# A change to a kernel

A Trainium2 kernel in Tile. Each change is traced through the code before it is run; then its result is given, and at the end why.

## The inputs

From the reference program:

~~~python
kernel_name = 'mk_conv_seq_d2_conv_nchw512_101b3e'
~~~

The reference program's inputs, by name, type and shape:

~~~text
x: float32 [8, 512, 32, 32]
L0_conv_gn_w: float32 [512]
L0_conv_gn_b: float32 [512]
L0_conv_qkv_w: float32 [1536, 512]
L0_conv_qkv_b: float32 [1536]
L0_conv_proj_w: float32 [512, 512]
L0_conv_proj_b: float32 [512]
L1_conv_wq: float32 [512, 512]
L1_conv_wk: float32 [512, 512]
L1_conv_wv: float32 [512, 512]
L1_conv_wo: float32 [512, 512]
L1_conv_ln_w: float32 [512]
L1_conv_ln_b: float32 [512]
~~~

## The kernel

This version passes the check below. Parts that the changes do not touch are left out, as marked.

~~~python
from contextlib import ExitStack
import concourse.bass as bass
import concourse.tile as tile
from concourse import mybir
from concourse.bass import ts
from concourse.masks import make_identity, make_lower_triangular
from concourse._compat import with_exitstack
F32 = mybir.dt.float32
BF16 = mybir.dt.bfloat16
I32 = mybir.dt.int32
AF = mybir.ActivationFunctionType
ALU = mybir.AluOpType
AX = mybir.AxisListType
PSUM = bass.MemoryType.PSUM
DRAM = bass.MemoryType.DRAM
P = 128
B = 8
C = 512
N = 1024
CT = C // P
NB = N // P
NH = 2
HALF = N // NH
HEADS = 8
HD = 64
NPAIR = HEADS // 2
GROUP = 16
TOP = 256
RT = TOP // P
GN_EPS = 1e-5
LN_EPS = 1e-5
QK_SCALE = HD ** -0.5
SEL_SCALE = C ** -0.5
CLIP = 80.0
XT = 4
ET = mybir.EngineType
ORDERED = {ET.PE, ET.DVE, ET.Activation, ET.Pool}
F32_MAX = 3.4028234663852886e38
RSQRT_GUESS = 0x5F3759DF
SLOT = """
# ... lines 41 to 46 left out
BATCH = """
# ... lines 48 to 59 left out
END = """
# ... lines 61 to 92 left out
def in_order(text):
    steps = []
    for word in text.split():
        name = word.rstrip("+-")
        ahead = word.count("+") - word.count("-")
        kind = name.rstrip("0123456789")
        steps.append((kind, ahead, int(name[len(kind):] or 0)))
    return steps
@with_exitstack
def attention_then_topk_attention(
# ... lines 103 to 115 left out
    woT: bass.AP,
    ln_w: bass.AP,
    ln_b: bass.AP,
    out: bass.AP,
):
    nc = tc.nc
    const = ctx.enter_context(tc.tile_pool(name="const", bufs=1))
    dram = ctx.enter_context(tc.tile_pool(name="dram", bufs=1, space=DRAM))
    x1_dram = [dram.tile([P, CT, N], F32, tag=f"x1d{b}", name=f"x1d{b}") for b in range(B)]
    ident = const.tile([P, P], F32, tag="ident", name="ident")
    make_identity(nc, ident)
    def vector_of(src, cols, name):
        t = const.tile([P, cols], F32, tag=name, name=name)
        nc.scalar.dma_start(t, src)
        return t
    def rsqrt(pool, ve, cols, name):
        y = pool.tile([P, cols], F32, tag="rs_y", name=f"rs_y_{name}")
        h = pool.tile([P, cols], I32, tag="rs_h", name=f"rs_h_{name}")
        nc.vector.tensor_scalar(h, ve.bitcast(I32), 1, None, ALU.logical_shift_right)
        nc.vector.tensor_scalar(y.bitcast(I32), h, -1, RSQRT_GUESS, ALU.mult, ALU.add)
        t = pool.tile([P, cols], F32, tag="rs_t", name=f"rs_t_{name}")
        for three in (3.0, 12.0, 768.0):
            nc.vector.tensor_mul(t, y, y)
            nc.vector.tensor_mul(t, t, ve)
            nc.vector.scalar_tensor_tensor(y, t, three, y, ALU.subtract, ALU.mult)
        return y, -1.0 / 8192.0
    xp = ctx.enter_context(tc.tile_pool(name="xp", bufs=1))
    wide = ctx.enter_context(tc.tile_pool(name="wide", bufs=1))
    keep_pool = ctx.enter_context(tc.tile_pool(name="r1", bufs=2))
    x_dram = [dram.tile([N, C], F32, tag=f"sx{b}", name=f"sx{b}") for b in range(B)]
    v_dram = [dram.tile([N, C], F32, tag=f"sv{b}", name=f"sv{b}") for b in range(B)]
    a_dram = [dram.tile([TOP, C], F32, tag=f"sa{b}", name=f"sa{b}") for b in range(B)]
    lw = vector_of(ln_w, CT, "lw")
    lb = vector_of(ln_b, CT, "lb")
    before = const.tile([P, P], F32, tag="before", name="before")
    iota_f = const.tile([P, TOP], F32, tag="iota_f", name="iota_f")
    token = const.tile([P, NB, 2], BF16, tag="token", name="token")
    def constants():
        make_lower_triangular(nc, before, val=1.0, diag=False)
        nc.gpsimd.iota(
            iota_f, pattern=[[1, TOP]], base=0, channel_multiplier=0,
            allow_small_or_imprecise_dtypes=True,
        )
        part = const.tile([P, 2, NB], F32, tag="part", name="part")
        nc.gpsimd.iota(
            part[:, 0, :], pattern=[[0, NB]], base=0, channel_multiplier=1,
            allow_small_or_imprecise_dtypes=True,
        )
        nc.gpsimd.iota(
            part[:, 1, :], pattern=[[P, NB]], base=0, channel_multiplier=0,
            allow_small_or_imprecise_dtypes=True,
        )
        nc.vector.tensor_copy(token, part.rearrange("p k a -> p a k"))
    def load_x1(b):
        if b % 2:
            t = pools["x2"].tile([P, CT, N], F32, tag="x2", name=f"x1_{b}")
        else:
            t = xp.tile([P, CT, N], F32, tag="x1", name=f"x1_{b}")
        for c in range(CT):
            nc.sync.dma_start(t[:, c, :], x1_dram[b][:, c, :])
        x1[b] = t
    def load_layer1():
        t = wide.tile([P, CT, 3 * C], F32, tag="w3", name="w1")
        for i, (name, src) in enumerate((("q", wqT), ("k", wkT), ("vo", None))):
            w[name] = t[:, :, ts(i, C)]
        load_x1(0)
        for name, src in (("q", wqT), ("k", wkT)):
            nc.sync.dma_start(w[name], src.rearrange("(k p) o -> p k o", p=P))
    tiles, pools, x1, w = {}, {"r1": keep_pool}, {}, {}
    def bank(key):
        if key not in tiles:
            tiles[key] = pools["g"].tile(
                [P, C], F32, tag="g", name="b_" + "_".join(map(str, key))
            )
        return tiles[key]
    def get(pool, key, shape, tag, bufs, dtype=F32):
        if key not in tiles:
            name = "_".join(map(str, key))
            tiles[key] = pools[pool].tile(shape, dtype, tag=tag, name=name, bufs=bufs)
        return tiles[key]
    def row(b, j):
        pt = bank(("pt", b, j))
        for c in range(CT):
            nc.tensor.transpose(pt[:, ts(c, P)], x1[b][:, c, ts(j, P)], ident)
    def square(b, j):
        norm = get("r1", ("norm", b), [P, NB], "norm", 2)
        sq = keep_pool.tile([P, C], F32, tag="sq", name=f"sq_{b}_{j}", bufs=1)
        nc.scalar.activation(sq, tiles["pt", b, j], AF.Square, accum_out=norm[:, j : j + 1])
    def keep_row(b, j):
        nc.scalar.copy(get("r1", ("xT", b, j), [P, C], "xT", XT), tiles["pt", b, j])
    def put(b, j):
        nc.scalar.dma_start(x_dram[b][ts(j, P), :], tiles["xT", b, j])
    def finite(b, _):
        norm = tiles["norm", b]
        fin = keep_pool.tile([P, NB], F32, tag="fin", name=f"fin_{b}")
        nc.vector.tensor_scalar(fin, norm, 0.0, F32_MAX, ALU.max, ALU.min)
        col = get("r1", ("col", b), [P, NB], "col", 2)
        nc.vector.scalar_tensor_tensor(col, norm, F32_MAX, fin, ALU.is_le, ALU.mult)
    def spread_row(b, j):
        pi = bank(("pi", b, j))
        for i in range(NB // 2):
            nb = j * (NB // 2) + i
            nc.tensor.transpose(
                pi[:, ts(i, P)], tiles["col", b][:, nb : nb + 1].broadcast_to([P, P]), ident
            )
    def imp(b, j):
        t = get("rp", ("imp", b), [P, N], "imp", 1)
        nc.scalar.copy(t[:, ts(j, HALF)], tiles["pi", b, j])
    def count(b, j):
        cnt = get("r1", ("count", b), [P, 3, NB], "count", 2)
        imps = tiles["imp", b]
        mine = tiles["col", b][:, j : j + 1]
        lo, hi = j * P, (j + 1) * P
        junk = tiles.get("junk")
        if junk is None:
            junk = pools["rp"].tile([P, N], F32, tag="junk", name=f"junk_{b}_{j}", bufs=1)
        if lo:
            nc.vector.tensor_scalar(
                junk[:, :lo], imps[:, :lo], mine, None, ALU.is_ge, ALU.add,
                accum_out=cnt[:, 0, j : j + 1],
            )
        else:
            nc.vector.memset(cnt[:, 0, 0:1], 0.0)
        nc.vector.tensor_scalar(
            junk[:, lo:], imps[:, lo:], mine, None, ALU.is_gt, ALU.add,
            accum_out=cnt[:, 1, j : j + 1],
        )
        nc.vector.scalar_tensor_tensor(
            junk[:, lo:hi], imps[:, lo:hi], mine, before, ALU.is_equal, ALU.mult,
            accum_out=cnt[:, 2, j : j + 1],
        )
    def vo(b, j):
        pv = bank(("pv", b, j))
        for k in range(CT):
            nc.tensor.matmul(
                pv, x1[b][:, k, ts(j, P)], w["vo"][:, k, :],
                start=(k == 0), stop=(k == CT - 1),
            )
    def vkeep(b, j):
        if ("V", b) not in tiles:
            if b % 3:
                tiles["V", b] = pools["up"].tile([P, NB, C], F32, tag=f"V{b % 3}", name=f"V_{b}")
            else:
                tiles["V", b] = xp.tile([P, CT, N], F32, tag="x0", name=f"V_{b}").rearrange(
                    "p c (a n) -> p (c a) n", n=C
                )
        V = tiles["V", b]
        nc.scalar.copy(V[:, j, :], tiles["pv", b, j])
    def vput(b, j):
        nc.scalar.dma_start(v_dram[b][ts(j, P), :], tiles["V", b][:, j, :])
    def place(b, _):
        cnt = tiles["count", b]
        t = get("rp", ("place", b), [P, NB], "place", 2)
        nc.vector.tensor_add(t, cnt[:, 0, :], cnt[:, 1, :])
        nc.vector.tensor_add(t, t, cnt[:, 2, :])
        nc.vector.tensor_copy(get("rp", ("at", b), [P, NB], "at", 4, mybir.dt.uint32), t)
    def pick(b, j):
        for i in range(NB // 2):
            nb = j * (NB // 2) + i
            t = get("rp", ("pick", b, nb), [P, TOP], "pick", NB, BF16)
            nc.vector.tensor_scalar(
                t, iota_f, tiles["place", b][:, nb : nb + 1], None, ALU.is_equal
            )
    def holder(b, _):
        pn = bank(("pn", b))
        for rb in range(RT):
            for nb in range(NB):
                nc.tensor.matmul(
                    pn[:, ts(rb, 2)], tiles["pick", b, nb][:, ts(rb, P)], token[:, nb, :],
                    start=(nb == 0), stop=(nb == NB - 1),
                )
    def who(b, _):
        f = pools["rp"].tile([P, RT], F32, tag="who", name=f"who_{b}")
        pn = tiles["pn", b][:, : 2 * RT].rearrange("p (r k) -> p r k", k=2)
        nc.vector.tensor_reduce(f, pn, AX.X, ALU.add)
        nc.vector.tensor_copy(get("rp", ("who", b), [P, RT], "holder", 2, mybir.dt.uint32), f)
    def gather(name, pool, src):
        def step(b, _):
            t = get(pool, (name, b), [P, RT, C], name, 2)
            for rb in range(RT):
                nc.gpsimd.indirect_dma_start(
                    t[:, rb, :], None, src[b][:, :],
                    bass.IndirectOffsetOnAxis(
                        ap=tiles["who", b][:, rb : rb + 1], axis=0
                    ),
                    bounds_check=N - 1, oob_is_err=False,
                )
        return step
    def selt(b, j):
        pt = bank(("st", b, j)).rearrange("p (a n) -> p a n", n=TOP)
        for a in range(2):
            for rb in range(RT):
                nc.tensor.transpose(
                    pt[:, a, ts(rb, P)], tiles["sel", b][:, rb, ts(2 * j + a, P)], ident
                )
    def selk(b, j):
        t = get("mp", ("selT", b), [P, CT, TOP], "selT", 1)
        nc.scalar.copy(
            t[:, 2 * j : 2 * j + 2, :],
            tiles["st", b, j].rearrange("p (a n) -> p a n", n=TOP),
        )
    def qk(b, i):
        which, rb = divmod(i, RT)
        pp = bank(("pp", b, i))
        for k in range(CT):
            nc.tensor.matmul(
                pp, tiles["selT", b][:, k, ts(rb, P)], w["qk"[which]][:, k, :],
                start=(k == 0), stop=(k == CT - 1),
            )
    def stats(b, i):
        bs = pools["mp"].tile([P, 6], F32, tag="bs", name=f"lbs_{b}_{i}", bufs=4)
        nc.vector.bn_stats(bs, tiles["pp", b, i])
        mv = get("mp", ("mv", b, i), [P, 2], "mv", 6)
        nc.vector.bn_aggr(mv, bs)
        nc.vector.tensor_scalar_add(
            get("mp", ("ve", b, i), [P, 1], "ve", 6), mv[:, 1:2], LN_EPS
        )
    def root(b, i):
        nc.scalar.activation(
            get("mp", ("sd", b, i), [P, 1], "sd", 6), tiles["ve", b, i], AF.Sqrt
        )
    def normal(b, i):
        which, rb = divmod(i, RT)
        ve, y = tiles["ve", b, i], tiles["sd", b, i]
        nc.vector.reciprocal(y, y)
        t = pools["mp"].tile([P, 1], F32, tag="nt", name=f"nt_{b}_{i}", bufs=4)
# ... lines 342 to 344 left out
        nc.vector.tensor_mul(t, t, y)
        rows_ = get("mp", ("rows", b, which), [P, RT, C], "rows", 2)
        nc.vector.tensor_scalar(
            rows_[:, rb, :], tiles["pp", b, i], tiles["mv", b, i][:, 0:1], t,
            ALU.subtract, ALU.mult,
        )
    def normt(b, i):
        which, c2 = divmod(i, CT // 2)
        pt = bank(("nt", b, i)).rearrange("p (a n) -> p a n", n=TOP)
        for a in range(2):
            for rb in range(RT):
                nc.tensor.transpose(
                    pt[:, a, ts(rb, P)],
                    tiles["rows", b, which][:, rb, ts(2 * c2 + a, P)], ident,
                )
    def scale(b, i):
        which, c2 = divmod(i, CT // 2)
        pt = tiles["nt", b, i].rearrange("p (a n) -> p a n", n=TOP)
        t = get("mp", ("t", b, which), [P, CT, TOP], "t" + "qk"[which], 1)
        for a in range(2):
            c = 2 * c2 + a
            if which == 0:
                nc.scalar.activation(
                    t[:, c, :], pt[:, a, :], AF.Identity,
                    bias=lb[:, c : c + 1], scale=lw[:, c : c + 1],
                )
            else:
                nc.vector.tensor_scalar(
                    t[:, c, :], pt[:, a, :], lw[:, c : c + 1], lb[:, c : c + 1],
                    ALU.mult, ALU.add,
                )
    def score(b, rb):
        if ("sc", b) not in tiles:
            bank(("sc", b))
        psc = tiles["sc", b].rearrange("p (a n) -> p a n", n=TOP)
        for k in range(CT):
            nc.tensor.matmul(
                psc[:, rb, :], tiles["t", b, 0][:, k, ts(rb, P)], tiles["t", b, 1][:, k, :],
                start=(k == 0), stop=(k == CT - 1),
            )
    def clip(b, _):
        psc = tiles["sc", b].rearrange("p (a n) -> p a n", n=TOP)
        fin = pools["mp"].tile([P, RT, TOP], F32, tag="sfin", name=f"sfin_{b}", bufs=1)
        nc.vector.tensor_scalar(fin, psc, 0.0, 0.0, ALU.mult, ALU.is_equal)
        s = get("mp", ("s", b), [P, RT, TOP], "s", 1)
        nc.vector.tensor_scalar(s, psc, SEL_SCALE, CLIP, ALU.mult, ALU.min)
        nc.vector.scalar_tensor_tensor(s, s, -CLIP, fin, ALU.max, ALU.mult)
        nc.vector.tensor_reduce(
            get("mp", ("nm", b), [P, RT], "nm", 2), s, AX.X, ALU.max, negate=True
        )
    def exp(b, _):
        s, den = tiles["s", b], get("mp", ("den", b), [P, RT], "den", 2)
        for rb in range(RT):
            nc.scalar.activation(
                s[:, rb, :], s[:, rb, :], AF.Exp, bias=tiles["nm", b][:, rb : rb + 1],
                accum_out=den[:, rb : rb + 1],
            )
    def inv(b, _):
        nc.vector.reciprocal(tiles["den", b], tiles["den", b])
    def probt(b, _):
        pt = bank(("ppt", b)).rearrange("p (a n) -> p a n", n=TOP)
        for jb in range(RT):
            for rb in range(RT):
                nc.tensor.transpose(
                    pt[:, jb, ts(rb, P)], tiles["s", b][:, rb, ts(jb, P)], ident
                )
    def probk(b, _):
        nc.scalar.copy(
            get("mp", ("sT", b), [P, RT, TOP], "sT", 1),
            tiles["ppt", b].rearrange("p (a n) -> p a n", n=TOP),
        )
    def att(b, rb):
        pa = bank(("pa", b, rb))
        for jb in range(RT):
            nc.tensor.matmul(
                pa, tiles["sT", b][:, jb, ts(rb, P)], tiles["vs", b][:, jb, :],
                start=(jb == 0), stop=(jb == RT - 1),
            )
    def attk(b, rb):
        t = get("mp", ("att", b), [P, RT, C], "att", 1)
        nc.vector.tensor_scalar_mul(
            t[:, rb, :], tiles["pa", b, rb], tiles["den", b][:, rb : rb + 1]
        )
    def attput(b, _):
        nc.sync.dma_start(
            a_dram[b].rearrange("(r p) c -> p r c", p=P), tiles["att", b]
        )
    def fetch(b, j):
        nc.gpsimd.indirect_dma_start(
            tiles["V", b][:, j, :], None, a_dram[b][:, :],
            bass.IndirectOffsetOnAxis(ap=tiles["at", b][:, j : j + 1], axis=0),
            bounds_check=TOP - 1, oob_is_err=False,
        )
    def residual(b, i):
        ct, hf = divmod(i, NH)
        t = get("op", ("y", b, i), [P, HALF], "y", 6)
        nc.sync.dma_start(t, x1_dram[b][:, ct, ts(hf, HALF)])
    def back(b, i):
        ct, hf = divmod(i, NH)
        po = bank(("po", b, i))
        for j in range(HALF // P):
            nc.tensor.transpose(
                po[:, ts(j, P)],
                tiles["V", b][:, hf * (HALF // P) + j, ts(ct, P)], ident,
            )
    def add(b, i):
        ct, hf = divmod(i, NH)
        y = tiles["y", b, i]
        nc.vector.tensor_add(y, tiles["po", b, i], y)
        nc.sync.dma_start(out[b, ts(ct, P), ts(hf, HALF)], y)
# ... lines 455 to 464 left out
    EARLY = {"row", "square", "keep", "put", "finite", "spread", "imp", "count", "vo", "vkeep", "vput"}
    def layer1():
        with ExitStack() as st:
            for name, bufs in (("x2", 1), ("rp", 2), ("up", 1), ("mp", 2), ("op", 3)):
                pools[name] = st.enter_context(tc.tile_pool(name=f"{name}_1", bufs=bufs))
            pools["g"] = st.enter_context(tc.tile_pool(name="ps_g1", bufs=8, space=PSUM))
# ... lines 471 to 482 left out
            with tc.manual_schedule(engines=ORDERED):
                for _ in range(4):
                    residual(*next(loads))
                for name, b, i in steps:
# ... lines 487 to 490 left out
                    if name == "add":
                        for one in [next(loads, None)]:
                            if one:
                                residual(*one)
    def layer0():
        with ExitStack() as st:
            qp = st.enter_context(tc.tile_pool(name="qp", bufs=2))
            wpool = st.enter_context(tc.tile_pool(name="w0", bufs=1))
            vp = st.enter_context(tc.tile_pool(name="vp", bufs=2))
            op = st.enter_context(tc.tile_pool(name="op0", bufs=NPAIR + 2))
            ep = st.enter_context(tc.tile_pool(name="ep", bufs=14))
            mp = st.enter_context(tc.tile_pool(name="mp0", bufs=1))
            ap = st.enter_context(tc.tile_pool(name="ap", bufs=2))
            rp = st.enter_context(tc.tile_pool(name="rp0", bufs=2))
            sp = st.enter_context(tc.tile_pool(name="sp", bufs=2))
            ps_m = st.enter_context(tc.tile_pool(name="ps_m", bufs=1, space=PSUM))
            ps_s = st.enter_context(tc.tile_pool(name="ps_s", bufs=2, space=PSUM))
            ps_a = st.enter_context(tc.tile_pool(name="ps_a", bufs=1, space=PSUM))
            ps_g = st.enter_context(tc.tile_pool(name="ps_g", bufs=1, space=PSUM))
            def load_x(b):
                t = xp.tile([P, CT, N], F32, tag=f"x{b % 2}", name=f"x_{b}")
                for c in range(CT):
                    nc.sync.dma_start(t[:, c, :], x[b, ts(c, P), :])
                return t
            hs = {0: load_x(0)}
            gw = vector_of(gn_w, CT, "gw")
            gb = vector_of(gn_b, CT, "gb")
            wqkv = wide.tile([P, CT, 3 * C], F32, tag="w3", name="wqkv")
            wsrc = qkv_wT.rearrange("(k p) o -> p k o", p=P)
            for part in range(3):
                nc.sync.dma_start(wqkv[:, :, ts(part, C)], wsrc[:, :, ts(part, C)])
            bqkv = vector_of(qkv_b, 3 * CT, "bqkv")
            wp = wpool.tile([P, CT, C], F32, tag="wp", name="wp")
            nc.sync.dma_start(wp, proj_wT.rearrange("(k p) o -> p k o", p=P))
            bp = vector_of(proj_b, CT, "bp")
            gmat = wpool.tile([P, P], F32, tag="gmat", name="gmat")
            g3 = gmat.rearrange("p (g j) -> p g j", j=GROUP)
            nc.gpsimd.memset(gmat, 1.0 / GROUP)
            nc.gpsimd.affine_select(
                out=g3, in_=g3, compare_op=ALU.is_ge, fill=0.0, base=0,
                pattern=[[-GROUP, P // GROUP], [0, GROUP]], channel_multiplier=1,
            )
            nc.gpsimd.affine_select(
                out=g3, in_=g3, compare_op=ALU.is_ge, fill=0.0, base=GROUP - 1,
                pattern=[[GROUP, P // GROUP], [0, GROUP]], channel_multiplier=-1,
            )
            ones0 = wpool.tile([P, P], F32, tag="ones0", name="ones0")
            nc.gpsimd.memset(ones0, 1.0)
            vs, qs, ks, os = {}, {}, {}, {}
            raw, high, sums, avs, dens, gns, groups, resid = {}, {}, {}, {}, {}, {}, {}, {}
            def norm_stats(b, c):
                if c == 0:
                    gns[b] = sp.tile([P, CT, 2], F32, tag="mv", name=f"mv_{b}")
                bs = sp.tile([P, NH, 6], F32, tag="bs", name=f"bs_{b}_{c}")
                for hf in range(NH):
                    nc.vector.bn_stats(bs[:, hf, :], hs[b][:, c, ts(hf, HALF)])
                nc.vector.bn_aggr(gns[b][:, c, :], bs)
            def mean_sum(b, pm):
                nc.tensor.matmul(pm[:, :CT], gmat, gns[b][:, :, 0], start=True, stop=True)
                groups[b] = pm
            def mean_take(b):
                gm = sp.tile([P, CT], F32, tag="gm", name=f"gm_{b}")
                nc.vector.tensor_copy(gm, groups[b][:, :CT])
                groups[b] = gm
            def spread_of(b):
                mv, gm = gns[b], groups[b]
                d = sp.tile([P, CT], F32, tag="gd", name=f"gd_{b}")
                nc.vector.tensor_sub(d, mv[:, :, 0], gm)
                nc.vector.tensor_mul(d, d, d)
                nc.vector.tensor_add(d, d, mv[:, :, 1])
                gns[b] = gm, d
            def variance_sum(b, pv):
                nc.tensor.matmul(pv[:, :CT], gmat, gns[b][1], start=True, stop=True)
                groups[b] = pv
            def variance_take(b):
                ve = sp.tile([P, CT], F32, tag="rs_ve", name=f"rs_ve_{b}")
                nc.vector.tensor_scalar_add(ve, groups[b][:, :CT], GN_EPS)
                groups[b] = ve
            def norm_factors(b):
                gm, (rstd, factor) = gns[b][0], rsqrt(sp, groups.pop(b), CT, f"gn{b}")
                sc = sp.tile([P, CT], F32, tag="gsc", name=f"gsc_{b}")
                nc.vector.scalar_tensor_tensor(sc, rstd, factor, gw, ALU.mult, ALU.mult)
                sh = sp.tile([P, CT], F32, tag="gsh", name=f"gsh_{b}")
                nc.vector.tensor_mul(sh, gm, sc)
                nc.vector.tensor_sub(sh, gb, sh)
                gns[b] = sc, sh
            def norm_apply(b, c):
                xt = hs[b]
                sc, sh = gns[b]
                nc.vector.tensor_scalar(
                    xt[:, c, :], xt[:, c, :], sc[:, c : c + 1], sh[:, c : c + 1],
                    ALU.mult, ALU.add,
                )
            NORM = {
                (-3, "max", 7): [(norm_stats, 0)], (-2, "div", 0): [(norm_stats, 1)],
                (-1, "div", 0): [(norm_stats, 2)], (0, "div", 0): [(norm_stats, 3)],
                (0, "neg", 0): [(mean_take,), (spread_of,)], (1, "neg", 0): [(variance_take,)],
                (2, "max", 7): [(norm_factors,)],
                (3, "sub", 5): [(norm_apply, c) for c in range(CT)],
            }
            NORM1 = {
                (-1, "max", 7): [(norm_stats, 0), (norm_stats, 1)],
                (0, "div", 0): [(norm_stats, 2)], (0, "sub", 5): [(norm_stats, 3)],
            }
            def norms(t, name, j):
                for b in {t // (NPAIR * NH) + 1, (t + 3) // (NPAIR * NH) + 1}:
                    at = t - (b - 1) * NPAIR * NH
                    if 0 < b < B:
                        todo = NORM.get((at, name, j), [])
                        if b == 1 and at <= 0 and name != "neg":
                            todo = NORM1.get((at, name, j), [])
                        for step, *which in todo:
                            step(b, *which)
            def project(p, which, hf):
                b, hp = divmod(p, NPAIR)
                all_ = (qs, ks)[which]
                ot = which * CT + hp
                def fill(pq):
                    for k in range(CT):
                        nc.tensor.matmul(
                            pq, wqkv[:, k, ts(ot, P)], hs[b][:, k, ts(hf, HALF)],
                            start=(k == 0), stop=(k == CT - 1),
                        )
                def empty(pq):
                    if hf == 0:
                        all_[p] = qp.tile([P, N], F32, tag="qk"[which], name=f"{'qk'[which]}_{p}")
                    nc.scalar.activation(
                        all_[p][:, ts(hf, HALF)], pq, AF.Identity, bias=bqkv[:, ot : ot + 1],
                    )
                return fill, empty
            def v_tokens(m, part):
                b, hm = divmod(m, NPAIR // 2)
                def fill(pv):
                    for j in range(2):
                        for k in range(CT):
                            nc.tensor.matmul(
                                pv[:, ts(j, 2 * P)], hs[b][:, k, ts(2 * part + j, P)],
                                wqkv[:, k, 2 * C + hm * 2 * P : 2 * C + (hm + 1) * 2 * P],
                                start=(k == 0), stop=(k == CT - 1),
                            )
                def empty(pv):
                    if part == 0:
                        vs[m] = vp.tile([P, NB, 2 * P], F32, tag="v", name=f"v_{m}")
                    nc.scalar.copy(
                        vs[m][:, ts(part, 2), :], pv.rearrange("p (a c) -> p a c", c=2 * P)
                    )
                return fill, empty
            def project_out(b, mt, hf):
                def fill(po):
                    for k in range(CT):
                        nc.tensor.matmul(
                            po, wp[:, k, ts(mt, P)], os[b * NPAIR + k][:, ts(hf, HALF)],
                            start=(k == 0), stop=(k == CT - 1),
                        )
                def empty(po):
                    xr = resid.pop((b, mt, hf))
                    nc.vector.scalar_tensor_tensor(
                        xr, po, pb[:, mt : mt + 1], xr, ALU.add, ALU.add,
                    )
                    nc.sync.dma_start(x1_dram[b][:, mt, ts(hf, HALF)], xr)
                return fill, empty
            def load_residual(b, mt, hf):
                xr = rp.tile([P, HALF], F32, tag="xr", name=f"xr_{b}_{mt}_{hf}")
                nc.sync.dma_start(xr, x[b, ts(mt, P), ts(hf, HALF)])
                resid[b, mt, hf] = xr
            pb = wpool.tile([P, CT], F32, tag="pb", name="pb")
            def bias_out(mt):
                def fill(pt):
                    for k in range(CT):
                        nc.tensor.matmul(
                            pt[:, :1], wp[:, k, ts(mt, P)],
                            bqkv[:, 2 * CT + k : 2 * CT + k + 1],
                            start=(k == 0), stop=(k == CT - 1),
                        )
                def empty(pt):
                    nc.vector.tensor_add(pb[:, mt : mt + 1], pt[:, :1], bp[:, mt : mt + 1])
                return fill, empty
            PAIRS = B * NPAIR
            UNITS = PAIRS * NH
            def side(t):
                todo = []
                p, hf = divmod(t, NH)
                b, at = divmod(t, NPAIR * NH)
                m, part = divmod(t, 2 * NH)
                if hf == 0 and p + 1 < PAIRS:
                    todo += [project(p + 1, 1, h) for h in range(NH)]
                if hf == 1 and p + 2 < PAIRS:
                    todo += [project(p + 2, 0, h) for h in range(NH)]
                if m + 1 < PAIRS // 2:
                    todo.append(v_tokens(m + 1, part))
                if 1 <= at <= CT:
                    if b:
                        todo += [project_out(b - 1, at - 1, h) for h in range(NH)]
                    else:
                        todo.append(bias_out(at - 1))
                if t == UNITS - 3:
                    todo += [turned_values(mt) for mt in range(CT)] + [joint(0)]
                if t == UNITS - 2:
                    todo += [joint(c) for c in range(1, CT)] + [token_rows(j) for j in range(2)]
                if t == UNITS - 1:
                    todo += [token_rows(j) for j in range(2, 7)]
                return todo
            def turned_values(mt):
                def fill(pt):
                    for c in range(CT):
                        nc.tensor.transpose(pt[:, ts(c, P)], pair[:, c, ts(mt, P)], ident)
                def empty(pt):
                    if mt == 0:
                        tiles["wvn"] = vp.tile([P, NB, 2 * P], F32, tag="v", name="wvn").rearrange(
                            "p (m a) c -> p m (a c)", m=CT
                        )
                    nc.scalar.copy(tiles["wvn"][:, mt, :], pt)
                pair = tiles["pair"]
                return fill, empty
            def joint(c):
                def fill(pt):
                    for mt in range(CT):
                        nc.tensor.matmul(
                            pt, tiles["wvn"][:, mt, ts(c, P)], tiles["pair"][:, mt, C:],
                            start=(mt == 0), stop=(mt == CT - 1),
                        )
                def empty(pt):
                    nc.scalar.copy(w["vo"][:, c, :], pt)
                return fill, empty
            def token_rows(j):
                def fill(pt):
                    tiles["pt", 0, j] = pt
                    row(0, j)
                def empty(pt):
                    square(0, j)
                    keep_row(0, j)
                    put(0, j)
                return fill, empty
            def token_values(j):
                def fill(pv):
                    tiles["pv", 0, j] = pv
                    vo(0, j)
                def empty(pv):
                    vkeep(0, j)
                    vput(0, j)
                return fill, empty
            sides, banks = {}, {}
            def fill(t, i):
                if t not in sides:
                    sides[t] = side(t)
                if i < len(sides[t]):
                    banks[t, i] = ps_g.tile([P, HALF], F32, tag="g", name=f"g_{t}_{i}")
                    sides[t][i][0](banks[t, i])
            def empty(t, i):
                if (t, i) in banks:
                    sides[t][i][1](banks.pop((t, i)))
            def scores(t, j):
                p, hf = divmod(t, NH)
                sc = ps_s.tile([P, 2, HALF], F32, tag="s", name=f"sc_{t}_{j}")
# ... lines 745 to 751 left out
                raw[t, j] = ep.tile([P, 2, HALF], F32, tag="e", name=f"e_{t}_{j}")
            def keep(t, j):
                nc.scalar.copy(raw[t, j], banks["s", t, j])
            def highest(t, j):
                if j == 1:
                    high[t] = mp.tile([P, 2, HALF], F32, tag="high", name=f"high_{t}")
                nc.vector.tensor_tensor(
                    high[t], banks["s", t, j], raw[t, 0] if j == 1 else high[t], ALU.max
                )
            def turn(t, _):
                m = high.pop(t).rearrange("p a n -> p (a n)")
                pt = ps_s.tile([P, 2 * HALF // P, P], F32, tag="s", name=f"pt_{t}")
                for i in range(2 * HALF // P):
                    nc.tensor.transpose(pt[:, i, :], m[:, ts(i, P)], ident)
                banks["t", t] = pt
            def negate(t, _):
                nm = sp.tile([P, 2 * HALF // P], F32, tag="nm", name=f"nm_{t}")
                nc.vector.tensor_reduce(nm, banks.pop(("t", t)), AX.X, ALU.max, negate=True)
                high[t] = nm
            def spread(t, _):
                nm = high.pop(t)
                ns = ps_m.tile([P, 2, HALF], F32, tag="m", name=f"ns_{t}")
# ... lines 774 to 779 left out
            def shift(t, j):
                nc.vector.tensor_tensor(raw[t, j], raw[t, j], high[t], ALU.add)
            def exponential(t, j):
                nc.scalar.activation(raw[t, j], raw[t, j], AF.Exp, scale=QK_SCALE)
            def add(t, j):
                if j == 1:
                    sums[t] = ap.tile([P, 2, HALF], F32, tag="es", name=f"es_{t}", bufs=1)
                nc.gpsimd.tensor_add(sums[t], raw[t, 0] if j == 1 else sums[t], raw[t, j])
            def values(t, j):
                p, hf = divmod(t, NH)
                if j == FIRST:
                    avs[t] = ps_a.tile([P, HALF], F32, tag="av", name=f"av_{t}")
# ... lines 792 to 798 left out
            def total(t, _):
                den = ps_s.tile([P, 2, HALF], F32, tag="s", name=f"den_{t}")
                b, at = divmod(t, NPAIR * NH)
                if b + 1 < B and at < 2:
                    (mean_sum, variance_sum)[at](b + 1, den[:, 1, :])
                es = sums.pop(t)
                for hh in range(2):
                    nc.tensor.matmul(
                        den[HD * hh : HD * hh + HD, 0, :], ones0[:, :HD], es[:, hh, :],
                        start=True, stop=True,
                    )
                dens[t] = den
            def take(t, _):
                ri = ap.tile([P, HALF], F32, tag="ri", name=f"ri_{t}")
                nc.scalar.copy(ri, dens[t][:, 0, :])
                dens[t] = ri
            def invert(t, _):
                nc.vector.reciprocal(dens[t], dens[t])
            def divide(t, _):
                p, hf = divmod(t, NH)
                if hf == 0:
                    os[p] = op.tile([P, N], F32, tag="o", name=f"o_{p}")
                nc.vector.tensor_mul(os[p][:, ts(hf, HALF)], avs.pop(t), dens.pop(t))
            STEPS = {
                "sc": scores, "keep": keep, "max": highest, "turn": turn, "neg": negate,
                "spread": spread, "sub": shift, "exp": exponential, "add": add, "val": values,
                "den": total, "take": take, "inv": invert, "div": divide,
                "fill": fill, "empty": empty,
            }
            order = in_order(SLOT)
            by_age = sorted(
                (-ahead, i, j) for i, (name, ahead, j) in enumerate(order) if name == "val"
            )
            FIRST, LAST = by_age[0][2], by_age[-1][2]
            last = []
            def also(step):
                if len(last) % 3 == 2:
                    pt = ps_g.tile([P, HALF], F32, tag="g", name=f"last_{len(last)}")
                else:
                    pt = ps_s.tile([P, 2, HALF], F32, tag="s", name=f"last_{len(last)}")[:, 0, :]
                step[0](pt)
                last.append((step[1], pt))
                if len(last) > 1:
                    last[-2][0](last[-2][1])
            def importance(j):
                def fill(pi):
                    tiles["pi", 0, j] = pi
                    spread_row(0, j)
                return fill, lambda pi: imp(0, j)
            def spare(name):
                return ep.tile([P, 2, HALF], F32, tag="e", name=name).rearrange("p a n -> p (a n)")
            def count_first(j):
                tiles["junk"] = spare(f"junk_{j}")
                count(0, j)
                del tiles["junk"]
            def begin_layer1():
                also(token_rows(7))
                also(token_values(0))
                finite(0, 0)
                also(token_values(1))
                tiles["imp", 0] = spare("imp_0")
                also(importance(0))
                also(importance(1))
                also(token_values(2))
                count_first(0)
                count_first(1)
                total(UNITS - 1, 0)
            def finish():
                outs = [(mt, hf) for hf in range(NH) for mt in range(CT)]
                for i, one in enumerate(outs):
                    load_residual(B - 1, *one)
                    also(project_out(B - 1, *one))
                    if i < 5:
                        also(token_values(3 + i))
                    if i < 6:
                        count_first(2 + i)
                last[-1][0](last[-1][1])
            with tc.manual_schedule(engines=ORDERED):
                for c in range(CT):
                    norm_stats(0, c)
                mean_sum(0, ps_g.tile([P, HALF], F32, tag="g", name="pm_0"))
                mean_take(0)
                spread_of(0)
                variance_sum(0, ps_g.tile([P, HALF], F32, tag="g", name="pv_0"))
                variance_take(0)
                norm_factors(0)
                for c in range(CT):
                    norm_apply(0, c)
                first = [project(0, which, hf) for which in (1, 0) for hf in range(NH)]
                first += [v_tokens(0, part) for part in range(2 * NH)]
                first += [project(1, 0, hf) for hf in range(NH)]
                for i, (begin, end) in enumerate(first):
                    pt = ps_g.tile([P, HALF], F32, tag="g", name=f"first_{i}")
                    begin(pt)
                    end(pt)
                for t in range(-1, UNITS + 1):
                    b, at = divmod(t, NPAIR * NH)
                    if t == -1:
                        hs[1] = load_x(1)
                    if 0 <= t and at == CT + 1 and b + 2 < B:
                        hs[b + 2] = load_x(b + 2)
                    if b == B - 1 and at == 0:
                        pair = tiles["pair"] = xp.tile([P, CT, N], F32, tag="x0", name="pair")
                        for i, src in enumerate((wvT, woT)):
                            nc.sync.dma_start(
                                pair[:, :, ts(i, C)], src.rearrange("(k p) o -> p k o", p=P)
                            )
                    if t == 2:
                        constants()
                    if t == UNITS - 3:
                        load_layer1()
                    if 0 < b < B and 1 <= at <= CT:
                        for hf in range(NH):
                            load_residual(b - 1, at - 1, hf)
                    for name, ahead, j in order:
                        if 0 <= t + ahead < UNITS and (name, t) != ("den", UNITS - 1):
                            STEPS[name](t + ahead, j)
                        norms(t, name, j)
                    if t == UNITS - 1:
                        begin_layer1()
                finish()
    layer0()
    layer1()
def kernel(**inputs):
# ... lines 923 to 927 left out
    def whole(a):
        return _np.ascontiguousarray(a)
    def columns(a):
        return whole(_np.reshape(a, (-1, P)).T)
    i = {name: _np.asarray(a) for name, a in inputs.items()}
    laid = {
# ... lines 934 to 944 left out
        "woT": whole(i["L1_conv_wo"].T),
        "ln_w": columns(i["L1_conv_ln_w"]),
        "ln_b": columns(i["L1_conv_ln_b"]),
    }
    nc = _bacc.Bacc("TRN2", target_bir_lowering=False, num_devices=1)
    arrays, args = {}, []
    for name, a in laid.items():
        arrays[f"in_{name}_dram"] = a
        args.append(
            nc.dram_tensor(f"in_{name}_dram", a.shape, _mybir.dt.from_np(a.dtype), kind="ExternalInput").ap()
        )
    args.append(nc.dram_tensor("out_0_dram", (B, C, N), F32, kind="ExternalOutput").ap())
# ... lines 957 to 961 left out
~~~

## The check

Each version is built for the chip and then run in the instruction-level simulator with its race detector on. The run must end, and the outputs must be finite and agree with the reference within bounds. A version can fail by a data race, a semaphore race, a deadlock, NaN or inf, wrong values, a read of memory that it has not written, or a refusal by the build. The simulator fills memory that was never written with NaN and refuses most reads of bytes that still belong to an earlier tile. Tile gives a tile its slot at its first write; tiles of one tag take their slots in the order in which the code first writes them, while other ready work may be reordered; a deadlock over slots is found when the kernel is built.

## Change 1, to the kernel above

~~~diff
--- before.py
+++ after.py
@@ -145,12 +145,12 @@
     x_dram = [dram.tile([N, C], F32, tag=f"sx{b}", name=f"sx{b}") for b in range(B)]
     v_dram = [dram.tile([N, C], F32, tag=f"sv{b}", name=f"sv{b}") for b in range(B)]
     a_dram = [dram.tile([TOP, C], F32, tag=f"sa{b}", name=f"sa{b}") for b in range(B)]
-    lw = vector_of(ln_w, CT, "lw")
-    lb = vector_of(ln_b, CT, "lb")
     before = const.tile([P, P], F32, tag="before", name="before")
     iota_f = const.tile([P, TOP], F32, tag="iota_f", name="iota_f")
     token = const.tile([P, NB, 2], BF16, tag="token", name="token")
     def constants():
+        w["ln_w"] = vector_of(ln_w, CT, "lw")
+        w["ln_b"] = vector_of(ln_b, CT, "lb")
         make_lower_triangular(nc, before, val=1.0, diag=False)
         nc.gpsimd.iota(
             iota_f, pattern=[[1, TOP]], base=0, channel_multiplier=0,
@@ -366,11 +366,11 @@
             if which == 0:
                 nc.scalar.activation(
                     t[:, c, :], pt[:, a, :], AF.Identity,
-                    bias=lb[:, c : c + 1], scale=lw[:, c : c + 1],
+                    bias=w["ln_b"][:, c : c + 1], scale=w["ln_w"][:, c : c + 1],
                 )
             else:
                 nc.vector.tensor_scalar(
-                    t[:, c, :], pt[:, a, :], lw[:, c : c + 1], lb[:, c : c + 1],
+                    t[:, c, :], pt[:, a, :], w["ln_w"][:, c : c + 1], w["ln_b"][:, c : c + 1],
                     ALU.mult, ALU.add,
                 )
     def score(b, rb):
@@ -517,7 +517,7 @@
             gb = vector_of(gn_b, CT, "gb")
             wqkv = wide.tile([P, CT, 3 * C], F32, tag="w3", name="wqkv")
             wsrc = qkv_wT.rearrange("(k p) o -> p k o", p=P)
-            for part in range(3):
+            for part in (1, 0, 2):
                 nc.sync.dma_start(wqkv[:, :, ts(part, C)], wsrc[:, :, ts(part, C)])
             bqkv = vector_of(qkv_b, 3 * CT, "bqkv")
             wp = wpool.tile([P, CT, C], F32, tag="wp", name="wp")
@@ -589,15 +589,17 @@
                 (3, "sub", 5): [(norm_apply, c) for c in range(CT)],
             }
             NORM1 = {
-                (-1, "max", 7): [(norm_stats, 0), (norm_stats, 1)],
-                (0, "div", 0): [(norm_stats, 2)], (0, "sub", 5): [(norm_stats, 3)],
+                (-1, "max", 3): [(norm_stats, 0), (norm_stats, 1)],
+                (-1, "max", 7): [(norm_stats, 2), (norm_stats, 3)],
+                (3, "div", 0): [(norm_apply, 0)], (3, "sub", 5): [(norm_apply, 1)],
+                (3, "sub", 6): [(norm_apply, 2)], (3, "max", 7): [(norm_apply, 3)],
             }
             def norms(t, name, j):
                 for b in {t // (NPAIR * NH) + 1, (t + 3) // (NPAIR * NH) + 1}:
                     at = t - (b - 1) * NPAIR * NH
                     if 0 < b < B:
                         todo = NORM.get((at, name, j), [])
-                        if b == 1 and at <= 0 and name != "neg":
+                        if b == 1 and name != "neg" and at != 2:
                             todo = NORM1.get((at, name, j), [])
                         for step, *which in todo:
                             step(b, *which)
@@ -649,21 +651,30 @@
                     )
                     nc.sync.dma_start(x1_dram[b][:, mt, ts(hf, HALF)], xr)
                 return fill, empty
-            def load_residual(b, mt, hf):
-                xr = rp.tile([P, HALF], F32, tag="xr", name=f"xr_{b}_{mt}_{hf}")
+            def load_residual(b, mt, hf, xr=None):
+                if xr is None:
+                    xr = rp.tile([P, HALF], F32, tag="xr", name=f"xr_{b}_{mt}_{hf}")
                 nc.sync.dma_start(xr, x[b, ts(mt, P), ts(hf, HALF)])
                 resid[b, mt, hf] = xr
             pb = wpool.tile([P, CT], F32, tag="pb", name="pb")
-            def bias_out(mt):
+            def bias_row():
                 def fill(pt):
                     for k in range(CT):
                         nc.tensor.matmul(
-                            pt[:, :1], wp[:, k, ts(mt, P)],
-                            bqkv[:, 2 * CT + k : 2 * CT + k + 1],
-                            start=(k == 0), stop=(k == CT - 1),
+                            pt, bqkv[:, 2 * CT + k : 2 * CT + k + 1].broadcast_to([P, P]),
+                            wp[:, k, :], start=(k == 0), stop=(k == CT - 1),
                         )
                 def empty(pt):
-                    nc.vector.tensor_add(pb[:, mt : mt + 1], pt[:, :1], bp[:, mt : mt + 1])
+                    resid["row"] = rp.tile([P, C], F32, tag="xr", name="bias_row")
+                    nc.scalar.copy(resid["row"], pt)
+                return fill, empty
+            def bias_columns():
+                def fill(pt):
+                    row_ = resid.pop("row")
+                    for mt in range(CT):
+                        nc.tensor.transpose(pt[:, ts(mt, P)], row_[:, ts(mt, P)], ident)
+                def empty(pt):
+                    nc.vector.tensor_add(pb, pt.rearrange("p (m q) -> p m q", q=P)[:, :, 0], bp)
                 return fill, empty
             PAIRS = B * NPAIR
             UNITS = PAIRS * NH
@@ -674,22 +685,34 @@
                 m, part = divmod(t, 2 * NH)
                 if hf == 0 and p + 1 < PAIRS:
                     todo += [project(p + 1, 1, h) for h in range(NH)]
+                if t == 0:
+                    todo = [v_tokens(0, 2), v_tokens(0, 3)] + todo + [project(1, 0, 0)]
+                    return todo
+                if t == 1:
+                    todo += [project(1, 0, 1), v_tokens(1, 0)]
                 if hf == 1 and p + 2 < PAIRS:
                     todo += [project(p + 2, 0, h) for h in range(NH)]
                 if m + 1 < PAIRS // 2:
                     todo.append(v_tokens(m + 1, part))
-                if 1 <= at <= CT:
-                    if b:
-                        todo += [project_out(b - 1, at - 1, h) for h in range(NH)]
-                    else:
-                        todo.append(bias_out(at - 1))
+                if b and 1 <= at <= CT:
+                    todo += [project_out(b - 1, at - 1, h) for h in range(NH)]
+                if 2 <= t <= 3:
+                    todo.append((bias_row, bias_columns)[t - 2]())
+                if t == UNITS - 4:
+                    held.append(todo.pop(1))
+                    todo = [
+                        todo[0], todo[1], turned_values(0), todo[2], turned_values(1),
+                        turned_values(2),
+                    ]
                 if t == UNITS - 3:
-                    todo += [turned_values(mt) for mt in range(CT)] + [joint(0)]
+                    todo += [held.pop(), turned_values(3)] + [joint(c) for c in range(3)]
                 if t == UNITS - 2:
-                    todo += [joint(c) for c in range(1, CT)] + [token_rows(j) for j in range(2)]
+                    todo += [joint(3)] + [token_values(j) for j in range(3)] + [token_rows(0)]
                 if t == UNITS - 1:
-                    todo += [token_rows(j) for j in range(2, 7)]
+                    todo += [token_values(3), token_values(4)]
+                    todo += [project_out(B - 1, mt, 0) for mt in range(3)]
                 return todo
+            held = []
             def turned_values(mt):
                 def fill(pt):
                     for c in range(CT):
@@ -830,16 +853,20 @@
                 (-ahead, i, j) for i, (name, ahead, j) in enumerate(order) if name == "val"
             )
             FIRST, LAST = by_age[0][2], by_age[-1][2]
-            last = []
+            last, count_of = [], [0]
             def also(step):
-                if len(last) % 3 == 2:
-                    pt = ps_g.tile([P, HALF], F32, tag="g", name=f"last_{len(last)}")
+                if count_of[0] % 3 == 2:
+                    pt = ps_g.tile([P, HALF], F32, tag="g", name=f"last_{count_of[0]}")
                 else:
-                    pt = ps_s.tile([P, 2, HALF], F32, tag="s", name=f"last_{len(last)}")[:, 0, :]
+                    pt = ps_s.tile([P, 2, HALF], F32, tag="s", name=f"last_{count_of[0]}")[:, 0, :]
                 step[0](pt)
+                flush()
                 last.append((step[1], pt))
-                if len(last) > 1:
-                    last[-2][0](last[-2][1])
+                count_of[0] += 1
+            def flush():
+                while last:
+                    end, pt = last.pop()
+                    end(pt)
             def importance(j):
                 def fill(pi):
                     tiles["pi", 0, j] = pi
@@ -851,28 +878,33 @@
                 tiles["junk"] = spare(f"junk_{j}")
                 count(0, j)
                 del tiles["junk"]
+            outs = [(CT - 1, 0)] + [(mt, 1) for mt in range(CT)]
             def begin_layer1():
-                also(token_rows(7))
-                also(token_values(0))
+                for one in outs[:2]:
+                    load_residual(B - 1, *one)
+                for one in (
+                    token_rows(3), token_rows(4), token_values(5), token_rows(5), token_rows(6),
+                    token_rows(7), token_values(6),
+                ):
+                    also(one)
                 finite(0, 0)
-                also(token_values(1))
                 tiles["imp", 0] = spare("imp_0")
                 also(importance(0))
                 also(importance(1))
-                also(token_values(2))
-                count_first(0)
-                count_first(1)
+                flush()
+                for j in range(2):
+                    count_first(j)
                 total(UNITS - 1, 0)
             def finish():
-                outs = [(mt, hf) for hf in range(NH) for mt in range(CT)]
                 for i, one in enumerate(outs):
-                    load_residual(B - 1, *one)
+                    if i > 1:
+                        load_residual(B - 1, *one, spare(f"xr_last_{3 + i}")[:, :HALF])
                     also(project_out(B - 1, *one))
-                    if i < 5:
-                        also(token_values(3 + i))
-                    if i < 6:
-                        count_first(2 + i)
-                last[-1][0](last[-1][1])
+                    count_first(2 + i)
+                    if i == 0:
+                        also(token_values(7))
+                count_first(7)
+                flush()
             with tc.manual_schedule(engines=ORDERED):
                 for c in range(CT):
                     norm_stats(0, c)
@@ -884,13 +916,26 @@
                 norm_factors(0)
                 for c in range(CT):
                     norm_apply(0, c)
-                first = [project(0, which, hf) for which in (1, 0) for hf in range(NH)]
-                first += [v_tokens(0, part) for part in range(2 * NH)]
-                first += [project(1, 0, hf) for hf in range(NH)]
-                for i, (begin, end) in enumerate(first):
-                    pt = ps_g.tile([P, HALF], F32, tag="g", name=f"first_{i}")
-                    begin(pt)
-                    end(pt)
+                FIRST_STEPS = {
+                    ("sc", 1): project(0, 0, 1), ("sc", 3): v_tokens(0, 0), ("sc", 5): v_tokens(0, 1),
+                    ("keep", 0): "empty", ("keep", 3): "empty", ("keep", 4): "empty",
+                }
+                pending = []
+                def first(step):
+                    if step == "empty":
+                        end, pt = pending.pop(0)
+                        end(pt)
+                    else:
+                        pool, tag = ((ps_g, "g"), (ps_a, "av"))[len(firsts) % 2]
+                        firsts.append(step)
+                        pt = pool.tile([P, HALF], F32, tag=tag, name=f"first_{len(firsts)}")
+                        step[0](pt)
+                        pending.append((step[1], pt))
+                firsts = []
+                for step in (
+                    project(0, 1, 0), project(0, 0, 0), "empty", project(0, 1, 1), "empty", "empty",
+                ):
+                    first(step)
                 for t in range(-1, UNITS + 1):
                     b, at = divmod(t, NPAIR * NH)
                     if t == -1:
@@ -910,10 +955,22 @@
                     if 0 < b < B and 1 <= at <= CT:
                         for hf in range(NH):
                             load_residual(b - 1, at - 1, hf)
+                    if t == UNITS - 1:
+                        for mt in range(3):
+                            load_residual(B - 1, mt, 0, spare(f"xr_last_{mt}")[:, :HALF])
                     for name, ahead, j in order:
                         if 0 <= t + ahead < UNITS and (name, t) != ("den", UNITS - 1):
                             STEPS[name](t + ahead, j)
+                        if t == -1 and (name, j) in FIRST_STEPS:
+                            first(FIRST_STEPS[name, j])
                         norms(t, name, j)
+                        if t == UNITS - 4 and name == "empty" and j == 4:
+                            fill(t, 5)
+                        if t == UNITS - 4 and (name, j) == ("exp", 6):
+                            empty(t, 5)
+                        if t == UNITS - 1 and (name, j) == ("fill", 1):
+                            also(token_rows(1))
+                            also(token_rows(2))
                     if t == UNITS - 1:
                         begin_layer1()
                 finish()
~~~

### Trace

1. Hunks in order.
- `lw`, `lb` move into `constants()` (t == 2), stored as `w["ln_w"]`, `w["ln_b"]`; same const tags; `scale` reads them there.
- The three `wqkv` part loads are issued as 1, 0, 2.
- `NORM1` and its condition change when batch 1's stats and applies run (DVE).
- `load_residual` can take a given buffer; `bias_out` becomes `bias_row` (t=2) and `bias_columns` (t=3), using one `xr` slot.
- `side(t)` moves work between units; `held` carries one projection from t=60 to t=61.
- `also` uses a counter and `flush`; `begin_layer1`/`finish` are reordered, with `spare` tiles (tag "e", 14 slots) for residuals.
- The opening uses `ps_g` and `ps_a` alternately, with hooks by step name; further hooks at t=60 and t=63.
- SLOT (lines 41 to 46) and the body of `scores`, `spread`, `values` are left out, so positions inside a slot are known only by inference.

2. Is `w` known when `constants` runs? `tiles, pools, x1, w = {}, {"r1": keep_pool}, {}, {}` runs before `layer0()`. `load_layer1` only adds q, k, vo keys. `scale` runs in layer 1, long after t=2. Closed by the call `if t == 2: constants()`.

3. The order of `wqkv` parts writes the same three disjoint column ranges, so nothing is lost.

4. Norms of batch 1. At t=-1, b = (2)//8+1 = 1, at=-1; `max 3` does stats 0 and 1, `max 7` does 2 and 3. `hs[1]` is loaded at the top of t=-1. `total(0)` calls `mean_sum(1, ...)` with all four columns present. `neg` at 0 and 1 still uses NORM, and at=2 keeps NORM's `norm_factors`. At t=3 the applies cover c = 0..3. The first reader of normalised `hs[1]` is `v_tokens(2, 0)`, in side(4). All applies precede it in the code, and each column is applied once.

5. Bias. `bias_row`: stationary [128,128] broadcast of a bqkv column, moving `wp[:, k, :]` [128,512], output 512 fp32, one bank. Every row is sum_k b[k]·wp[k,n]. Transposes give `pt[p, mt*128+q] = row[q, mt*128+p]`; column q=0 is the channel mt*128+p, matching `bp`. One PSUM input plus SBUF `bp` on DVE is legal; TensorE takes the stationary operand from SBUF. `row` is set at empty(2,3) and popped at fill(3,3). First use of `pb` is `project_out(0, ...)` at t=9. The `xr` tag has no other user before t=9.

6. Opening banks. Index 0 k-half 0 in `ps_g`, 1 q-half 0 in `ps_a`, empty, 2 k-half 1 in `ps_g`, empty, empty. The pending list is then empty. Hooks: `sc 1` takes `ps_a`, `sc 3` takes `ps_g`, `sc 5` takes `ps_a`; empties at keep 0, 3, 4. `sc 5` needs the bank that keep 0 releases; ACT can reach keep 0 without PE's `sc 5`, because `ps_s` has only two slots and keeps must follow scores closely. A popping keep 4 after `sc 5` fits an order sc j+1, keep j. The exact order is unseen. Banks total 2+4+1+1 = 8, as before.

7. Coverage of early projections. t=0: v(0,2), v(0,3), k1 both halves, q1 half 0: five. t=1: q1 half 1, v(1,0), q2 both, v(1,1): five. t=2 and t=3 give v(1,2), v(1,3). Scores run at most one unit ahead since the loop starts at -1, so unit 2 (at t=1) has k1 and q1 half 0, and unit 3 (at t=2) has q1 half 1. Are v(0,2), v(0,3) emptied before `val 4..7` of unit 0? They are the first two fills of t=0; the positions of `val` are not printed.

8. t=60: p=30, hf=0, b=7, at=4. todo = [k31a, k31b, po, po]; pop(1) holds k31b; new list [k31a, po, tv0, po, tv1, tv2], six. `fill(t, 5)` after `empty 4`, `empty(t, 5)` at `exp 6`. The passing lists reach five entries, so index 4 is served. Whether `exp 6` follows `empty 4` is unseen.

9. Is there a slot cycle at `wvn`? It needs `vs[14]` free, last read by unit 59's late values. At t=56 the passing code has v_tokens(15,0) at index 2, whose `empty` allocates in the same tag with the same predecessor lag. tv0 is also index 2. The same order of PE and ACT steps serves it, so no new cycle arises.

10. `load_layer1` at t=61 writes new tiles of the tags that the held k31b reads, `hs[7]` (tag x1) and `wqkv` (tag w3). The new tiles take slots at first write; the sync queue is not in `ORDERED`, so its loads can wait for k31b at fill(61,0). k31b itself waits on nothing of theirs. `joint(0)` writes `w["vo"]` at index 2, after it. No cycle. Does unit 62's score read k31's second half too early? Those scores run at t=61, key blocks 4..7 being the second half; k31b is the slot's first fill. Position unseen but plausible.

11. t=61: [k31b, tv3, joint 0..2]; t=62: [joint 3, values 0..2, row 0]; t=63: [values 3, 4, po mt 0..2 half 0]. tv3 is copied at index 1 before joint 0 at index 2, provided fills and empties alternate, which a one-bank `ps_g` suggests. V_0 takes x0 once `pair` is done: joint 3 is its last reader and precedes values 0. The half-0 outputs need unit 62's division, done in slot 63 at the latest; fill 2 must follow `div`. `NORM1`'s listing has `div` before `sub 5` at the same t, so it is likely early in the slot.

12. Tail. rows 1, 2 use `ps_s` while `ps_g` holds values 4; the pending one is emptied by `flush` in the first `also` of `begin_layer1`. Rows 0..7 are complete: `also(v6)` flushes row 7 before `finite`. Values 5, 6, then 7 in `finish`; outputs 3+5 = 8; counts 0,1, 2..6, 7. `flush()` precedes `count_first`, so both halves of `imp` are written.

13. "e" slots: 8 for unit 63, 3 residuals, imp, two junks: 14, even with none of those freed. Later residuals take freed slots. The `xr` slots hold outs[0] and outs[1]; i>1 uses spares. Residuals load, are read and stored only over `:HALF`.

14. The counts, values and slots all close; what remains depends on unseen SLOT positions (steps 6, 7, 8, 10, 11). The riskiest new access is unit 62's read of k31's late half, written by `[held.pop(), turned_values(3)]` at index 0 of t=61. No printed line shows a failure, so the forecast is a pass.

Verdict before the run: it passes the check (chance of passing: 77 in 100).

### Result

The version passed the check.

## Why change 1 passed

A near version read memory that it had not written, or went out of bounds:

~~~text
RuntimeError: Attempt to read data for sbuf tensor imp_0_10300 (id: 1099) accessed memory that's potentially conflicting with
  - e_62_4_9894 (line 775, id: 1054)
~~~

From that version to this one:

~~~diff
--- before.py
+++ after.py
@@ -854,14 +854,18 @@
             )
             FIRST, LAST = by_age[0][2], by_age[-1][2]
-            last = []
+            last, count_of = [], [0]
             def also(step):
-                if len(last) % 3 == 2:
-                    pt = ps_g.tile([P, HALF], F32, tag="g", name=f"last_{len(last)}")
+                if count_of[0] % 3 == 2:
+                    pt = ps_g.tile([P, HALF], F32, tag="g", name=f"last_{count_of[0]}")
                 else:
-                    pt = ps_s.tile([P, 2, HALF], F32, tag="s", name=f"last_{len(last)}")[:, 0, :]
+                    pt = ps_s.tile([P, 2, HALF], F32, tag="s", name=f"last_{count_of[0]}")[:, 0, :]
                 step[0](pt)
+                flush()
                 last.append((step[1], pt))
-                if len(last) > 1:
-                    last[-2][0](last[-2][1])
+                count_of[0] += 1
+            def flush():
+                while last:
+                    end, pt = last.pop()
+                    end(pt)
             def importance(j):
                 def fill(pi):
@@ -888,4 +892,5 @@
                 also(importance(0))
                 also(importance(1))
+                flush()
                 for j in range(2):
                     count_first(j)
@@ -900,5 +905,5 @@
                         also(token_values(7))
                 count_first(7)
-                last[-1][0](last[-1][1])
+                flush()
             with tc.manual_schedule(engines=ORDERED):
                 for c in range(CT):
~~~

The easiest place to break is the end of `begin_layer1`. `also` runs a step's copy only when a later call or a flush reaches it, so after `also(importance(1))` the copy `imp(0, 1)`, which writes the second half of `imp_0`, is still pending. `count_first(0)` has `lo` = 0 and reads `imps[:, 0:]`, all 1024 columns. The added `flush()` between them runs that copy first.

The near version lacks that line. Its `also(importance(1))` runs only the first half's copy, by `last[-2][0](last[-2][1])`. `imp_0` had taken its slot from tag "e" at that write, and its second half still held the earlier tile's bytes. The message names both: a read of `imp_0` conflicting with `e_62_4`. Which half was read is not printed there, but the code leaves only the second unwritten.

The kernel before the change was protected by `also(token_values(2))`, which stood after `also(importance(1))` and so ran its copy; the change moves that call away. Because `flush` pops each entry, a copy already run is not run again by the next `also`.

The deciding rule comes from the code and the message: a copy deferred in program order must be issued before its reader. Behaviour on a chip: not run.

The trace in hindsight. The forecast was right. Step 12 decided it: "`flush()` precedes `count_first`, so both halves of `imp` are written" is the line whose absence broke the near version. Step 14 picked k31's late half as the riskiest access instead; the near run points to `imp_0`. Steps 6, 7, 8, 10 and 11 rested on positions in the left-out SLOT text, and step 4's "All applies precede it in the code" also needs the unseen lead of `fill`. The pass settles these doubts for the simulator and the build only.

To carry over. Where each call runs the previous call's deferred copy, moving a later call away can strand the last copy; check that something issues it before the first read of its tile.
